# A change to a kernel

A Trainium2 kernel in Tile for eight cores. Each change is traced through the code before it is run; then its result is given, and at the end why.

## The inputs

From the reference program:

~~~python
kernel_name = 'mk_seq_preln_d1_jaxref_r4_31269d'
~~~

The reference program's inputs, by name, type and shape, before any split over the cores:

~~~text
L0_attn_hidden_states: bfloat16 [1, 2048, 1024]
L0_attn_wq: bfloat16 [1024, 1024]
L0_attn_bq: bfloat16 [1024]
L0_attn_wk: bfloat16 [1024, 1024]
L0_attn_bk: bfloat16 [1024]
L0_attn_wv: bfloat16 [1024, 1024]
L0_attn_bv: bfloat16 [1024]
L0_attn_wl: bfloat16 [1024, 1024]
L0_attn_bl: bfloat16 [1024]
L0_ffn_w1: bfloat16 [2752, 1024]
L0_ffn_w2: bfloat16 [2752, 1024]
L0_ffn_w3: bfloat16 [1024, 2752]
~~~

## The kernel

This version passes the check below.

~~~python
from contextlib import ExitStack
from concourse import bass, mybir
from concourse.masks import make_identity
F32 = mybir.dt.float32
BF16 = mybir.dt.bfloat16
FP16 = mybir.dt.float16
I16 = mybir.dt.int16
ALU = mybir.AluOpType
ACT = mybir.ActivationFunctionType
AX = mybir.AxisListType
AXES = ("core_a", "core_b", "hbm")
GROUPS = [list(range(8))]
NF4 = [-1.0, -0.6961928009986877, -0.5250730514526367, -0.39491748809814453, -0.28444138169288635,
       -0.18477343022823334, -0.09105003625154495, 0.0, 0.07958029955625534, 0.16093020141124725,
       0.24611230194568634, 0.33791524171829224, 0.44070982933044434, 0.5626170039176941,
       0.7229568362236023, 1.0]
QS = 32767.0
ACT_STEPS = [14, 0, 13, 1]
DVE_STEPS = [7, 6, 8, 5, 9, 4, 10, 3, 11, 2, 12]
W12 = [(0, 6), (6, 11), (11, 16), (16, 22)]
W3 = [(0, 0, 11), (1, 0, 7), (1, 7, 11)]
NY = 2
BATCHES = [[7, 14, 6, 8, 0, 5, 9, 4], [13, 10, 3, 1, 11, 2, 12]]
NMAX = 1536
def fp16(v):
    import struct
    return struct.unpack("e", struct.pack("e", v))[0]
def input_shard_spec():
    return {
        "L0_attn_hidden_states": (None, AXES, None),
        "L0_attn_wq": (None, AXES),
        "L0_attn_wk": (None, AXES),
        "L0_attn_wv": (None, AXES),
        "L0_ffn_w1": (None, AXES),
        "L0_ffn_w2": (None, AXES),
    }
def kernel(tc, ins, outs):
    nc = tc.nc
    x_in = ins["L0_attn_hidden_states"][0]
    wqkv = [ins["L0_attn_wq"], ins["L0_attn_wk"], ins["L0_attn_wv"]]
    bqkv = [ins["L0_attn_bq"], ins["L0_attn_bk"], ins["L0_attn_bv"]]
    w1, w2, w3 = ins["L0_ffn_w1"], ins["L0_ffn_w2"], ins["L0_ffn_w3"]
    out = outs[0]
    pid = nc.sync.partition_id()
    es = ExitStack()
    ET = mybir.EngineType
    with es:
        es.enter_context(tc.manual_schedule(engines={ET.PE, ET.Activation, ET.DVE, ET.Pool}))
        big = es.enter_context(tc.sbuf_pool(name="big", bufs=1, reuse_waits="tile"))
        const = es.enter_context(tc.sbuf_pool(name="const", bufs=1))
        qp = es.enter_context(tc.sbuf_pool(name="quant", bufs=1))
        psA = es.enter_context(tc.psum_pool(name="psA", bufs=1))
        psM = es.enter_context(tc.psum_pool(name="psM", bufs=2))
        psT = es.enter_context(tc.psum_pool(name="psT", bufs=2))
        XB = 49152
        nblk = [(t1 - t0) * 2 - (1 if t1 == 22 else 0) for t0, t1 in W12] + [j1 - j0 for _, j0, j1 in W3]
        NW = len(W12)
        NCH = len(nblk)
        wqkvT = big.tile([128, 8, 3072], BF16, name="wqkvT", offset=0)
        w12T = [None] * len(W12)
        off = XB
        for c in range(NY):
            w12T[c] = big.tile([128, 8, nblk[c] * 128], BF16, name=f"w12T{c}", offset=off)
            off += 2048 * nblk[c]
        keep = es.enter_context(tc.sbuf_pool(name="keep", bufs=1))
        apool_es = ExitStack()
        ap = apool_es.enter_context(tc.sbuf_pool(name="attn", bufs=1))
        x = ap.tile([128, 2, 1024], BF16, name="x")
        wraw = ap.tile([128, 3, 1024], BF16, name="wraw", tag="U")
        def load_w(i, eng=nc.sync):
            eng.dma_start(out=wraw[:, i, :].rearrange("p (t c) -> p t c", c=128),
                              in_=wqkv[i].rearrange("(t p) c -> p t c", p=128))
        ident = const.tile([128, 128], BF16, name="ident")
        make_identity(nc, ident[:])
        load_w(0)
        load_w(1)
        nc.sync.dma_start(out=x[:, 0, :], in_=x_in[0:128, :])
        raws = {}
        def load(c, eng):
            if c < NW:
                t0, t1 = W12[c]
                raw = qp.tile([128, NMAX], BF16, name=f"raw{c}", tag="raw", bufs=2)
                full = min(t1, 21)
                dst = raw[:, 0:(full - t0) * 256].rearrange("p (t s c) -> p t s c", s=2, c=128)
                for s, w in enumerate((w1, w2)):
                    eng.dma_start(out=dst[:, :, s, :], in_=w[t0 * 128:full * 128, :].rearrange("(t p) c -> p t c", p=128))
                    if t1 == 22:
                        eng.dma_start(out=raw[64 * s:64 * s + 64, (21 - t0) * 256:(21 - t0) * 256 + 128],
                                      in_=w[2688:2752, :])
            else:
                b, j0, j1 = W3[c - NW]
                raw = qp.tile([128, NMAX], BF16, name=f"raw{c}", tag="raw", bufs=2)
                if j1 == 11:
                    nc.vector.memset(raw[64:128, (11 - j0) * 128 - 64:(11 - j0) * 128], 0.0)
                rows = w3[bass.ds(pid * 64 + b * 512, 64), :]
                for a in range(2):
                    e = min(a * 1408 + j1 * 128, 2752)
                    s = a * 1408 + j0 * 128
                    nc.sync.dma_start(out=raw[64 * a:64 * a + 64, 0:e - s], in_=rows[:, s:e])
            raws[c] = raw
        load(0, nc.sync)
        nc.sync.dma_start(out=x[:, 1, :], in_=x_in[128:256, :])
        biasp = ap.tile([128, 3072], BF16, name="biasp")
        nc.vector.memset(biasp[:], 0.0)
        ones = const.tile([128, 128], BF16, name="ones")
        nc.vector.memset(ones[:], 1.0)
        neghalf = const.tile([128, 1], F32, name="neghalf")
        nc.gpsimd.memset(neghalf[:], -0.5)
        nbias = const.tile([128, len(ACT_STEPS)], F32, name="nbias")
        id32 = const.tile([128, 32], BF16, name="id32")
        step_w = const.tile([128, 15, 32], FP16, name="step_w")
        weight = {}
        for ks in (range(7, 15), range(6, -1, -1)):
            have = 0.0
            for k in ks:
                want = NF4[k + 1] if k >= 7 else -NF4[k]
                d = 2.0 * fp16((want - have) * 0.5)
                have += d
                weight[k] = d
        offset = 0.0
        for j, k in enumerate(ACT_STEPS):
            offset += (0.5 if k >= 7 else -0.5) * weight[k]
            nc.gpsimd.memset(nbias[:, j:j + 1], -(NF4[k] + NF4[k + 1]) * 0.5 * QS)
        def step_consts():
            for j in range(4):
                nc.vector.tensor_copy(id32[32 * j:32 * j + 32, :], ident[32 * j:32 * j + 32, 32 * j:32 * j + 32])
            for k in range(15):
                w = weight[k] * 0.5 if k in ACT_STEPS else (weight[k] if k >= 7 else -weight[k])
                nc.vector.tensor_scalar(step_w[:, k, :], id32[:], w, None, op0=ALU.mult)
        def transpose_cols(src, n, dst):
            g = 0
            while g < n:
                w = min(1024, n - g)
                pt = psT.tile([128, 1024], BF16, name="pt", tag="pt")
                for b in range(0, w, 128):
                    nc.tensor.transpose(pt[:, b:b + 128], src[:, g + b:g + b + 128], ident[:])
                nc.scalar.copy(dst[:, g:g + w], pt[:, 0:w])
                g += w
        def ln_T(src, T):
            st = ap.tile([128, 2, 6], F32, name="st", tag="st", bufs=2)
            for h in range(2):
                nc.vector.bn_stats(st[:, h, :], src[:, h * 512:(h + 1) * 512])
            mv = ap.tile([128, 2], F32, name="mv", tag="mv", bufs=2)
            nc.vector.bn_aggr(mv[:], st[:])
            rs = ap.tile([128, 1], F32, name="rs", tag="rs", bufs=2)
            nc.vector.tensor_scalar(rs[:], mv[:, 1:2], 1e-5, None, op0=ALU.add)
            nc.gpsimd.tensor_tensor(rs[:], rs[:], neghalf[:], op=ALU.pow)
            xn = ap.tile([128, 1024], BF16, name="xn", tag="xn", bufs=2)
            nc.vector.tensor_scalar(xn[:], src, mv[:, 0:1], rs[:], op0=ALU.subtract, op1=ALU.mult)
            pt = psT.tile([128, 1024], BF16, name="pt", tag="pt")
            for k in range(8):
                nc.tensor.transpose(pt[:, k * 128:(k + 1) * 128], xn[:, k * 128:(k + 1) * 128], ident[:])
            return pt
        xT = ap.tile([128, 8, 256], BF16, name="xT")
        xTv = ap.tile([128, 8, 256], BF16, name="xTv")
        col1 = ExitStack()
        cc = col1.enter_context(tc.collective(replica_groups=GROUPS, sems=3 + NY,
                                              shared_outs=[wqkvT[:]] + [w12T[c][:] for c in range(NY)]))
        def send(cc, sem, dst, src):
            inc = cc.remote_dma_broadcast_einops(dst, src, remote_sem=sem, repeat="R p f -> S p R f")
            cc.wait_inc(sem, inc, acquire=[dst])
        def share_qkv(i):
            wst = ap.tile([128, 1024], BF16, name=f"wst{i}", tag=f"wst{i}")
            transpose_cols(wraw[:, i, :], 1024, wst)
            send(cc, cc.sems[i], wqkvT[:, :, i * 1024:(i + 1) * 1024], wst[:])
        share_qkv(0)
        load_w(2, nc.scalar)
        load(1, nc.scalar)
        for i in range(3):
            nc.scalar.dma_start(out=biasp[0:1, i * 1024:(i + 1) * 1024], in_=bqkv[i][:].unsqueeze(0))
        pts = []
        for T in range(2):
            if T == 0:
                share_qkv(1)
            pt = ln_T(x[:, T, :], T)
            nc.scalar.copy(xT[:, :, T * 128:(T + 1) * 128], pt[:].rearrange("p (k t) -> p k t", k=8))
            nc.scalar.copy(
                xTv[:, :, T * 128:(T + 1) * 128].rearrange("p k (c n) -> p k c n", c=4),
                pt[:].rearrange("p (k n c) -> p k c n", k=8, c=4))
        share_qkv(2)
        step_consts()
        GATE = [0]
        qx = [None]
        hook = [lambda ready: None]
        clock = {"dve": 0.0, "pe": 0.0}
        arrive = {}
        w3T = [None] * len(W3)
        def dve(us, after_pe=False):
            if after_pe:
                clock["dve"] = max(clock["dve"], clock["pe"] + 0.2)
            clock["dve"] += us
        def pe(us, ready=0.0):
            clock["pe"] = max(clock["pe"], ready) + us
        def quant_stream():
            colls = [col1]
            cur = [cc, 3]
            def next_block(shared, sems):
                colls[0].close()
                colls[0] = ExitStack()
                cur[0] = colls[0].enter_context(tc.collective(replica_groups=GROUPS, sems=sems,
                                                              shared_outs=[t[:] for t in shared]))
                cur[1] = 0
            def wrap_up(c, tail):
                nb = nblk[c]
                dve(0.1 + 4 * ((nb + 3) // 4) * 128 / 960, after_pe=True)
                res, parts = finish(c, *tail)
                yield True
                hook[0](clock["dve"] + 0.2)
                stg = transposed(c, res, parts)
                yield from share(c, stg)
            def parts_of(c):
                nb = nblk[c]
                L = (nb + 3) // 4
                full = nb - 3 * L
                return ([(128, 0, full)] if full else []) + ([(96, full, L)] if full < L else [])
            def spread_absmax(c, A, am16):
                nb = nblk[c]
                L = (nb + 3) // 4
                for j in range(4):
                    for g in range(4):
                        m = 2 * min(L, nb - g * L)
                        if m > 0:
                            nc.tensor.matmul(A[32 * g:32 * g + 32, j, 384:384 + m], id32[32 * j:32 * j + 32, :],
                                             am16[32 * j:32 * j + 32, 2 * g * L:2 * g * L + m],
                                             start=True, stop=True, tile_position=(32 * j, 32 * g))
                ams = qp.tile([128, 24], F32, name="ams", tag="ams", bufs=2)
                views = []
                for np_, y0, y1 in parts_of(c):
                    v = ams[0:np_, 8 * y0:8 * y1].rearrange("p (j b) -> p j b", j=4)
                    nc.scalar.copy(v, A[0:np_, :, 384 + 2 * y0:384 + 2 * y1])
                    views.append(v)
                return views
            def finish(c, A, ams):
                res = qp.tile([128, 4, 384], BF16, name="res", tag="res", bufs=1)
                for (np_, y0, y1), v in zip(parts_of(c), ams):
                    nc.vector.scalar_tensor_tensor(
                        res[0:np_, :, y0 * 128:y1 * 128].rearrange("p j (b e) -> p j b e", e=64),
                        A[0:np_, :, y0 * 128:y1 * 128].rearrange("p j (b e) -> p j b e", e=64), offset,
                        v.unsqueeze(3).to_broadcast([np_, 4, 2 * (y1 - y0), 64]),
                        op0=ALU.add, op1=ALU.mult)
                return res, parts_of(c)
            def transposed(c, res, parts):
                nb = nblk[c]
                L = (nb + 3) // 4
                stg = qp.tile([128, NMAX], BF16, name="stg", tag="stg", bufs=2)
                for np_, y0, y1 in parts:
                    ng = np_ // 32
                    for y in range(y0, y1):
                        pt = psT.tile([128, 4, 128], BF16, name="pt", tag="pt")
                        for j in range(4):
                            nc.tensor.transpose(pt[:, j, 0:np_], res[0:np_, j, y * 128:y * 128 + 128],
                                                ident[0:np_, 0:np_])
                        sv = stg[:, 0:4 * L * 128].rearrange("p (g y j r) -> p y g j r", g=4, j=4, r=32)
                        nc.scalar.copy(sv[:, y, 0:ng], pt[:, :, 0:np_].rearrange("p j (g r) -> p g j r", r=32))
                        pe(0.3)
                return stg
            def share(c, stg):
                n = nblk[c] * 128
                if c == NY:
                    while GATE[0] < 2:
                        yield False
                    o = 0
                    for k in range(NY, NW):
                        w12T[k] = big.tile([128, 8, nblk[k] * 128], BF16, name=f"w12T{k}", offset=o)
                        o += 2048 * nblk[k]
                    next_block(w12T[NY:NW], NW - NY)
                if c == NW:
                    while GATE[0] < 3:
                        yield False
                    o = XB
                    for k in range(len(W3)):
                        w3T[k] = big.tile([128, 8, nblk[NW + k] * 128], BF16, name=f"w3T{k}", offset=o)
                        o += 2048 * nblk[NW + k]
                    next_block(w3T, len(W3))
                dst = w12T[c] if c < NW else w3T[c - NW]
                send(cur[0], cur[0].sems[cur[1]], dst[:], stg[:, 0:n])
                cur[1] += 1
                arrive[c] = max(clock["dve"], clock["pe"]) + 3.0 + n * 0.0057
                if c == NCH - 1:
                    colls[0].close()
            def prepare(c):
                nb = nblk[c]
                n = nb * 128
                raw = raws.pop(c)
                rv = raw[:, 0:n].rearrange("p (b e) -> p b e", e=64)
                am = qp.tile([128, NMAX // 64], BF16, name="am", tag="am", bufs=2)
                z = qp.tile([128, NMAX // 64], F32, name="z", tag="z", bufs=2)
                r = qp.tile([128, NMAX // 64], F32, name="r", tag="r", bufs=2)
                b = 2 * nb
                nc.vector.tensor_reduce(am[:, 0:b], rv, axis=AX.X, op=ALU.max, apply_absolute_value=True)
                nc.vector.tensor_scalar(z[:, 0:b], am[:, 0:b], 0.0, None, op0=ALU.is_equal)
                nc.vector.tensor_tensor(z[:, 0:b], z[:, 0:b], am[:, 0:b], op=ALU.add)
                nc.vector.reciprocal(r[:, 0:b], z[:, 0:b])
                dve(n / 960 + 0.6)
                yield True
                q = qp.tile([128, NMAX], I16, name="q", tag="q", bufs=1)
                nc.vector.scalar_tensor_tensor(
                    q[:, 0:n].rearrange("p (b e) -> p b e", e=64), rv, QS,
                    r[:, 0:b].unsqueeze(2).to_broadcast([128, b, 64]), op0=ALU.mult, op1=ALU.mult)
                dve(n / 960 + 0.1)
                if c + 2 < NCH:
                    load(c + 2, nc.sync)
                return q, am
            tail = None
            pe_end = 0.0
            for c in range(NCH):
                q, am = yield from prepare(c)
                if tail is not None:
                    yield from wrap_up(c - 1, tail)
                    tail = None
                yield True
                if c == 1:
                    while GATE[0] < 1:
                        yield False
                nb = nblk[c]
                n = nb * 128
                L = (nb + 3) // 4
                A = psA.tile([128, 4, 512], F32, name="acc", tag="A")
                ams = spread_absmax(c, A, am)
                done = 0
                nd = na = 0
                clock["dve"] = max(clock["dve"], pe_end)
                for batch in BATCHES:
                    masks = []
                    for k in batch:
                        b = (NF4[k] + NF4[k + 1]) * 0.5 * QS
                        if k in ACT_STEPS:
                            pool, tag, bufs = (qp, "sg", 3) if na < 3 or c < 2 else (qx[0], "sgx", 1)
                            m = pool.tile([128, NMAX], FP16, name="sg", tag=tag, bufs=bufs)
                            j = ACT_STEPS.index(k)
                            nc.scalar.activation(m[:, 0:n], q[:, 0:n], ACT.Sign, bias=nbias[:, j:j + 1], scale=1.0)
                            na += 1
                        else:
                            pool, tag, bufs = (qp, "m", 6) if nd < 6 or c < 2 else (qx[0], "mx", 5)
                            m = pool.tile([128, NMAX], FP16, name="m", tag=tag, bufs=bufs)
                            nc.vector.tensor_scalar(m[:, 0:n], q[:, 0:n], b, None,
                                                    op0=ALU.is_gt if k >= 7 else ALU.is_le)
                            dve(n / 3840 + 0.07)
                            nd += 1
                        masks.append((k, m))
                    yield True
                    hook[0](clock["dve"] + 0.4)
                    for kk, mm in masks:
                        for j in range(4):
                            for g in range(4):
                                w = 128 * min(L, nb - g * L)
                                if w > 0:
                                    nc.tensor.matmul(A[32 * g:32 * g + 32, j, 0:w],
                                                     step_w[32 * j:32 * j + 32, kk, :],
                                                     mm[32 * j:32 * j + 32, g * L * 128:g * L * 128 + w],
                                                     start=(done == 0), stop=(done == 14),
                                                     tile_position=(32 * j, 32 * g))
                        done += 1
                    pe(0.2 + len(masks) * (0.02 + L * 0.06), clock["dve"] + 0.4)
                    yield True
                pe_end = clock["pe"]
                tail = (A, ams)
                if c == 0:
                    yield from wrap_up(0, tail)
                    tail = None
            yield from wrap_up(NCH - 1, tail)
        stream = quant_stream()
        over = [False]
        def step():
            try:
                return next(stream)
            except StopIteration:
                over[0] = True
                return False
        def pump(us):
            t = clock["dve"] + us
            while not over[0] and clock["dve"] < t:
                if not step():
                    return
        x1 = keep.tile([128, 2, 1024], F32, name="x1")
        x2T = keep.tile([128, 8, 256], BF16, name="x2T")
        def proj(T, i):
            y = ap.tile([128, 1024], BF16, name=f"qkv{T}{i}", tag=f"wst{i}" if T else f"qkv{i}")
            for h in range(2):
                pm = psM.tile([128, 512], F32, name="pm", tag="pm")
                o = i * 1024 + h * 512
                for k in range(8):
                    lhs = (xTv if i == 2 else xT)[:, k, T * 128:(T + 1) * 128]
                    nc.tensor.matmul(pm[:], lhs, wqkvT[:, k, o:o + 512], start=(k == 0), stop=False)
                nc.tensor.matmul(pm[:], ones[:], biasp[:, o:o + 512], start=False, stop=True)
                nc.scalar.copy(y[:, h * 512:(h + 1) * 512], pm[:])
            return y
        def to_heads(i, y):
            if i < 2:
                t = ap.tile([128, 32, 32], BF16, name=f"hd{i}", tag=f"hd{i}", bufs=2 - i)
                nc.vector.transpose(t[:].rearrange("p i h -> p h i"), y[:].rearrange("p (h d) -> p h d", d=32))
            else:
                t = ap.tile([128, 32, 33], BF16, name="vT", tag="vT")
                nc.gpsimd.memset(t[:, :, 32:33], 1.0)
                nc.vector.transpose(t[:, :, 0:32].rearrange("p n d -> p d n"), y[:].rearrange("p (t d) -> p d t", d=32))
            return t
        def scores(qT, kT):
            S = psA.tile([128, 4, 512], F32, name="S", tag="A")
            for i in range(32):
                c, i4 = i % 4, i // 4
                for j in range(4):
                    nc.tensor.matmul(S[32 * c:32 * c + 32, j, i4 * 32:i4 * 32 + 32],
                                     qT[32 * j:32 * j + 32, i, :], kT[32 * j:32 * j + 32, i, :],
                                     start=True, stop=True, tile_position=(32 * j, 32 * c))
            return S
        def softmax(S):
            Sv = S[:, :, 0:256].rearrange("p j (i t) -> p j i t", t=32)
            mx = ap.tile([128, 4, 8], F32, name="mx", tag="mx")
            nc.vector.tensor_reduce(mx[:], Sv, axis=AX.X, op=ALU.max)
            sp = ap.tile([128, 3072], BF16, name="sp", tag="U")
            sd = sp[:, 0:2048].bitcast(F32)
            P = sp[:, 2048:3072]
            nc.vector.tensor_tensor(sd.rearrange("p (j i t) -> p j i t", j=4, t=32), Sv,
                                    mx[:].unsqueeze(3).to_broadcast([128, 4, 8, 32]), op=ALU.subtract)
            nc.scalar.activation(P, sd, ACT.Exp, scale=32.0 ** -0.5)
            return P
        def context(PT, vT):
            O = psA.tile([128, 4, 512], F32, name="O", tag="A")
            for i4 in range(8):
                for j in range(4):
                    n = 8 * j + i4
                    for c in range(4):
                        nc.tensor.matmul(O[32 * j:32 * j + 32, c, i4 * 33:i4 * 33 + 33],
                                         PT[32 * c:32 * c + 32, n, :], vT[32 * c:32 * c + 32, n, :],
                                         start=True, stop=True, tile_position=(32 * c, 32 * j))
            return O
        def normalize(O):
            Ov = O[:, :, 0:264].rearrange("p c (i e) -> p c i e", e=33)
            rz = ap.tile([128, 4, 8], F32, name="rz", tag="rz")
            nc.vector.reciprocal(rz[:], Ov[:, :, :, 32])
            ctx = ap.tile([128, 32, 32], BF16, name="ctx", tag="ctx")
            nc.vector.tensor_tensor(ctx[:].rearrange("p (i c) d -> p c i d", c=4), Ov[:, :, :, 0:32],
                                    rz[:].unsqueeze(3).to_broadcast([128, 4, 8, 32]), op=ALU.mult)
            return ctx
        def x1T(T, ctx):
            ctxT = ap.tile([128, 1024], BF16, name="ctxT", tag="ctxT")
            nc.vector.transpose(ctxT[:].rearrange("p (h d) -> p d h", d=32), ctx[:].rearrange("p m d -> p d m"))
            nc.vector.tensor_tensor(x1[:, T, :], x[:, T, :], ctxT[:], op=ALU.add)
        def transposeP(P):
            PT = ap.tile([128, 32, 32], BF16, name="PT", tag="PT")
            nc.vector.transpose(PT[:].rearrange("p a b -> p (a b)"), P)
            return PT
        def steps(k):
            for _ in range(k):
                step()
        steps(2)
        q0 = proj(0, 0)
        steps(3)
        qT = to_heads(0, q0)
        q1 = proj(1, 0)
        steps(2)
        k0 = proj(0, 1)
        qT1 = to_heads(0, q1)
        while 0 not in arrive:
            step()
        kT = to_heads(1, k0)
        v0 = proj(0, 2)
        S0 = scores(qT, kT)
        k1 = proj(1, 1)
        P0 = softmax(S0)
        steps(1)
        PT = transposeP(P0)
        vT = to_heads(2, v0)
        v1 = proj(1, 2)
        O0 = context(PT, vT)
        kT = to_heads(1, k1)
        ctx0 = normalize(O0)
        S1 = scores(qT1, kT)
        x1T(0, ctx0)
        P1 = softmax(S1)
        ln2a = ln_T(x1[:, 0, :], 0)
        nc.scalar.copy(x2T[:, :, 0:128], ln2a[:].rearrange("p (k t) -> p k t", k=8))
        PT = transposeP(P1)
        vT = to_heads(2, v1)
        O1 = context(PT, vT)
        steps(1)
        ctx1 = normalize(O1)
        GATE[0] = 1
        x1T(1, ctx1)
        ln2b = ln_T(x1[:, 1, :], 1)
        nc.scalar.copy(x2T[:, :, 128:256], ln2b[:].rearrange("p (k t) -> p k t", k=8))
        steps(2)
        GATE[0] = 2
        apool_es.close()
        ap2 = es.enter_context(tc.sbuf_pool(name="ffn", bufs=1, reuse_waits="tile"))
        hT = ap2.tile([128, 22, 256], BF16, name="hT")
        qx[0] = ap2
        clock["dve"] = clock["pe"] = 0.0
        for c in arrive:
            arrive[c] = 0.0
        pend = []
        def mults():
            m, t, sl, gu, ready = pend.pop(0)
            clock["dve"] = max(clock["dve"], ready)
            nc.vector.tensor_tensor(hT[0:m, t, :], sl[0:m], gu[0:m, 1, :], op=ALU.mult)
            dve(0.35)
        def due():
            while pend and pend[0][4] <= clock["dve"]:
                mults()
        def fill_until(ready):
            while not over[0] and not (ready() and clock["pe"] <= clock["dve"] + 1.5):
                if not step():
                    break
                due()
        def ffn1_tile(c, t):
            t0, t1 = W12[c]
            m = 128 if t < 21 else 64
            o = (t - t0) * 256
            if len(pend) >= 2:
                mults()
            gu = psM.tile([128, 2, 256], F32, name="gu", tag="pm")
            for s in range(2):
                for k in range(8):
                    nc.tensor.matmul(gu[0:m, s, :], w12T[c][:, k, o + s * m:o + s * m + m], x2T[:, k, :],
                                     start=(k == 0), stop=(k == 7))
            pe(2.15, arrive[c])
            sl = ap2.tile([128, 256], F32, name="sl", tag="sl", bufs=3)
            nc.scalar.activation(sl[0:m], gu[0:m, 0, :], ACT.Silu)
            pend.append((m, t, sl, gu, clock["pe"] + 0.8))
        tiles = [(c, t) for c in range(NW) for t in range(*W12[c])]
        def arrived(c, slack=0.5):
            return c in arrive and arrive[c] <= max(clock["dve"], clock["pe"]) + slack
        def next_tile():
            c, t = tiles.pop(0)
            ffn1_tile(c, t)
            due()
            if not any(c < NY for c, _ in tiles):
                GATE[0] = 3
        def filler(ready):
            while tiles and clock["pe"] + 0.5 < ready and arrived(tiles[0][0], 0.0):
                next_tile()
        hook[0] = filler
        while tiles:
            fill_until(lambda: not tiles or arrived(tiles[0][0]))
            if tiles:
                next_tile()
        while pend:
            mults()
        ys = {}
        ysb = ap2.tile([128, 2, 2, 512], BF16, name="ysb")
        def ffn2(k, Ts=(0, 1)):
            b, j0, j1 = W3[k]
            if j0 == 0:
                ys[b] = [psM.tile([128, 512], F32, name=f"y{b}{T}", tag="pm") for T in range(2)]
            for j in range(j0, j1):
                fill_until(lambda: arrived(NW + k))
                for a in range(2):
                    t = 11 * a + j
                    m = 128 if t < 21 else 64
                    for T in Ts:
                        nc.tensor.matmul(
                            ys[b][T][:], hT[0:m, t, T * 128:(T + 1) * 128],
                            w3T[k][0:m, :, (j - j0) * 128 + a * 64:(j - j0) * 128 + a * 64 + 64],
                            start=(j == 0 and a == 0), stop=(j == 10 and a == 1))
                pe(0.54 * len(Ts), arrive[NW + k])
        def add_residual(b, T):
            nc.vector.tensor_tensor(ysb[:, b, T, :], x1[:, T, b * 512:(b + 1) * 512], ys[b][T][:], op=ALU.add)
        ffn2(0)
        for T in range(2):
            add_residual(0, T)
        ffn2(1)
        while not over[0]:
            step()
        every = [big.tile([128, 8, 512], BF16, name=f"every{i}", offset=8192 * i) for i in range(4)]
        with tc.collective(replica_groups=GROUPS, sems=4, shared_outs=[e[:] for e in every]) as cc2:
            for b in range(2):
                for T in range(2):
                    i = 2 * b + T
                    if b == 1:
                        ffn2(2, (T,))
                        add_residual(1, T)
                    send(cc2, cc2.sems[i], every[i][:], ysb[:, b, T, :])
                    ov = out[0].rearrange("(r T p) (b e) -> b T p r e", r=8, T=2, b=2)[b, T]
                    for h in range(2):
                        eng = nc.sync if h == 0 else nc.scalar
                        eng.dma_start(out=ov[:, 4 * h:4 * h + 4], in_=every[i][:, 4 * h:4 * h + 4])
~~~

## The check

Each version is built for the chip and then run in the instruction-level simulator with its race detector on. The run must end, and the outputs must be finite and agree with the reference within bounds. A version can fail by a data race, a semaphore race, a deadlock, NaN or inf, wrong values, a read of memory that it has not written, or a refusal by the build. The simulator fills memory that was never written with NaN and refuses most reads of bytes that still belong to an earlier tile. Tile gives a tile its slot at its first write; tiles of one tag take their slots in the order in which the code first writes them, while other ready work may be reordered; a deadlock over slots is found when the kernel is built.

## Change 1, to the kernel above

~~~diff
--- before.py
+++ after.py
@@ -98,7 +98,6 @@
                     s = a * 1408 + j0 * 128
                     nc.sync.dma_start(out=raw[64 * a:64 * a + 64, 0:e - s], in_=rows[:, s:e])
             raws[c] = raw
-        load(0, nc.sync)
         nc.sync.dma_start(out=x[:, 1, :], in_=x_in[128:256, :])
         biasp = ap.tile([128, 3072], BF16, name="biasp")
         nc.vector.memset(biasp[:], 0.0)
@@ -136,7 +135,7 @@
                     nc.tensor.transpose(pt[:, b:b + 128], src[:, g + b:g + b + 128], ident[:])
                 nc.scalar.copy(dst[:, g:g + w], pt[:, 0:w])
                 g += w
-        def ln_T(src, T):
+        def layernorm(src):
             st = ap.tile([128, 2, 6], F32, name="st", tag="st", bufs=2)
             for h in range(2):
                 nc.vector.bn_stats(st[:, h, :], src[:, h * 512:(h + 1) * 512])
@@ -147,6 +146,8 @@
             nc.gpsimd.tensor_tensor(rs[:], rs[:], neghalf[:], op=ALU.pow)
             xn = ap.tile([128, 1024], BF16, name="xn", tag="xn", bufs=2)
             nc.vector.tensor_scalar(xn[:], src, mv[:, 0:1], rs[:], op0=ALU.subtract, op1=ALU.mult)
+            return xn
+        def tokT(xn):
             pt = psT.tile([128, 1024], BF16, name="pt", tag="pt")
             for k in range(8):
                 nc.tensor.transpose(pt[:, k * 128:(k + 1) * 128], xn[:, k * 128:(k + 1) * 128], ident[:])
@@ -163,21 +164,28 @@
             wst = ap.tile([128, 1024], BF16, name=f"wst{i}", tag=f"wst{i}")
             transpose_cols(wraw[:, i, :], 1024, wst)
             send(cc, cc.sems[i], wqkvT[:, :, i * 1024:(i + 1) * 1024], wst[:])
+        def put_xT(T, xn):
+            pt = tokT(xn)
+            nc.scalar.copy(xT[:, :, T * 128:(T + 1) * 128], pt[:].rearrange("p (k t) -> p k t", k=8))
+            return pt
+        def put_xTv(T):
+            nc.scalar.copy(
+                xTv[:, :, T * 128:(T + 1) * 128].rearrange("p k (c n) -> p k c n", c=4),
+                xT[:, :, T * 128:(T + 1) * 128].rearrange("p k (n c) -> p k c n", c=4))
         share_qkv(0)
+        xn0 = layernorm(x[:, 0, :])
+        share_qkv(1)
+        load(0, nc.scalar)
         load_w(2, nc.scalar)
+        put_xT(0, xn0)
+        xn1 = layernorm(x[:, 1, :])
+        put_xT(1, xn1)
+        share_qkv(2)
+        put_xTv(0)
+        put_xTv(1)
         load(1, nc.scalar)
         for i in range(3):
             nc.scalar.dma_start(out=biasp[0:1, i * 1024:(i + 1) * 1024], in_=bqkv[i][:].unsqueeze(0))
-        pts = []
-        for T in range(2):
-            if T == 0:
-                share_qkv(1)
-            pt = ln_T(x[:, T, :], T)
-            nc.scalar.copy(xT[:, :, T * 128:(T + 1) * 128], pt[:].rearrange("p (k t) -> p k t", k=8))
-            nc.scalar.copy(
-                xTv[:, :, T * 128:(T + 1) * 128].rearrange("p k (c n) -> p k c n", c=4),
-                pt[:].rearrange("p (k n c) -> p k c n", k=8, c=4))
-        share_qkv(2)
         step_consts()
         GATE = [0]
         qx = [None]
@@ -235,7 +243,7 @@
                 for (np_, y0, y1), v in zip(parts_of(c), ams):
                     nc.vector.scalar_tensor_tensor(
                         res[0:np_, :, y0 * 128:y1 * 128].rearrange("p j (b e) -> p j b e", e=64),
-                        A[0:np_, :, y0 * 128:y1 * 128].rearrange("p j (b e) -> p j b e", e=64), offset,
+                        A[0:np_, :, y0 * 128:y1 * 128].rearrange("p j (b e) -> p j b e", e=64), offset if c else 0.0,
                         v.unsqueeze(3).to_broadcast([np_, 4, 2 * (y1 - y0), 64]),
                         op0=ALU.add, op1=ALU.mult)
                 return res, parts_of(c)
@@ -293,7 +301,8 @@
                 nc.vector.reciprocal(r[:, 0:b], z[:, 0:b])
                 dve(n / 960 + 0.6)
                 yield True
-                q = qp.tile([128, NMAX], I16, name="q", tag="q", bufs=1)
+                pool, tag = (qp, "q") if c < 2 or c % 2 else (qx[0], "qx")
+                q = pool.tile([128, NMAX], I16, name="q", tag=tag, bufs=1)
                 nc.vector.scalar_tensor_tensor(
                     q[:, 0:n].rearrange("p (b e) -> p b e", e=64), rv, QS,
                     r[:, 0:b].unsqueeze(2).to_broadcast([128, b, 64]), op0=ALU.mult, op1=ALU.mult)
@@ -309,14 +318,9 @@
                     yield from wrap_up(c - 1, tail)
                     tail = None
                 yield True
-                if c == 1:
-                    while GATE[0] < 1:
-                        yield False
                 nb = nblk[c]
                 n = nb * 128
                 L = (nb + 3) // 4
-                A = psA.tile([128, 4, 512], F32, name="acc", tag="A")
-                ams = spread_absmax(c, A, am)
                 done = 0
                 nd = na = 0
                 clock["dve"] = max(clock["dve"], pe_end)
@@ -324,7 +328,12 @@
                     masks = []
                     for k in batch:
                         b = (NF4[k] + NF4[k + 1]) * 0.5 * QS
-                        if k in ACT_STEPS:
+                        if k in ACT_STEPS and c == 0:
+                            m = qp.tile([128, NMAX], FP16, name="sg", tag="sg", bufs=3)
+                            nc.vector.tensor_scalar(m[:, 0:n], q[:, 0:n], b, 2.0 if k >= 7 else -2.0,
+                                                    op0=ALU.is_gt if k >= 7 else ALU.is_le, op1=ALU.mult)
+                            dve(n / 3840 + 0.07)
+                        elif k in ACT_STEPS:
                             pool, tag, bufs = (qp, "sg", 3) if na < 3 or c < 2 else (qx[0], "sgx", 1)
                             m = pool.tile([128, NMAX], FP16, name="sg", tag=tag, bufs=bufs)
                             j = ACT_STEPS.index(k)
@@ -339,6 +348,11 @@
                             nd += 1
                         masks.append((k, m))
                     yield True
+                    if done == 0:
+                        while c == 1 and GATE[0] < 1:
+                            yield False
+                        A = psA.tile([128, 4, 512], F32, name="acc", tag="A")
+                        ams = spread_absmax(c, A, am)
                     hook[0](clock["dve"] + 0.4)
                     for kk, mm in masks:
                         for j in range(4):
@@ -374,9 +388,10 @@
                     return
         x1 = keep.tile([128, 2, 1024], F32, name="x1")
         x2T = keep.tile([128, 8, 256], BF16, name="x2T")
-        def proj(T, i):
-            y = ap.tile([128, 1024], BF16, name=f"qkv{T}{i}", tag=f"wst{i}" if T else f"qkv{i}")
-            for h in range(2):
+        def proj(T, i, halves=(0, 1), y=None):
+            if y is None:
+                y = ap.tile([128, 1024], BF16, name=f"qkv{T}{i}", tag=f"wst{i}" if T else f"qkv{i}")
+            for h in halves:
                 pm = psM.tile([128, 512], F32, name="pm", tag="pm")
                 o = i * 1024 + h * 512
                 for k in range(8):
@@ -443,43 +458,47 @@
         def steps(k):
             for _ in range(k):
                 step()
+        q0 = proj(0, 0)
         steps(2)
-        q0 = proj(0, 0)
-        steps(3)
         qT = to_heads(0, q0)
+        steps(1)
         q1 = proj(1, 0)
         steps(2)
         k0 = proj(0, 1)
         qT1 = to_heads(0, q1)
+        steps(1)
+        kT = to_heads(1, k0)
+        steps(1)
+        S0 = scores(qT, kT)
+        v0 = proj(0, 2)
         while 0 not in arrive:
             step()
-        kT = to_heads(1, k0)
-        v0 = proj(0, 2)
-        S0 = scores(qT, kT)
         k1 = proj(1, 1)
         P0 = softmax(S0)
         steps(1)
         PT = transposeP(P0)
         vT = to_heads(2, v0)
-        v1 = proj(1, 2)
         O0 = context(PT, vT)
+        v1 = proj(1, 2, (0,))
+        ctx0 = normalize(O0)
         kT = to_heads(1, k1)
-        ctx0 = normalize(O0)
         S1 = scores(qT1, kT)
+        proj(1, 2, (1,), v1)
         x1T(0, ctx0)
         P1 = softmax(S1)
-        ln2a = ln_T(x1[:, 0, :], 0)
-        nc.scalar.copy(x2T[:, :, 0:128], ln2a[:].rearrange("p (k t) -> p k t", k=8))
+        xn0 = layernorm(x1[:, 0, :])
         PT = transposeP(P1)
         vT = to_heads(2, v1)
         O1 = context(PT, vT)
+        pt0 = tokT(xn0)
+        nc.scalar.copy(x2T[:, :, 0:128], pt0[:].rearrange("p (k t) -> p k t", k=8))
         steps(1)
         ctx1 = normalize(O1)
         GATE[0] = 1
         x1T(1, ctx1)
-        ln2b = ln_T(x1[:, 1, :], 1)
-        nc.scalar.copy(x2T[:, :, 128:256], ln2b[:].rearrange("p (k t) -> p k t", k=8))
-        steps(2)
+        xn1 = layernorm(x1[:, 1, :])
+        pt1 = tokT(xn1)
+        nc.scalar.copy(x2T[:, :, 128:256], pt1[:].rearrange("p (k t) -> p k t", k=8))
         GATE[0] = 2
         apool_es.close()
         ap2 = es.enter_context(tc.sbuf_pool(name="ffn", bufs=1, reuse_waits="tile"))
~~~

### Trace

**Step 1. Hunks in order.**
- H1: `load(0, nc.sync)` is removed from before the second x load.
- H2, H3: `ln_T` becomes `layernorm` (tags st, mv, rs, xn) and `tokT` (psT tag pt).
- H4: new `put_xT` and `put_xTv`. xTv is now copied from xT in SBUF. The opening is reordered, with `load(0, nc.scalar)` after `share_qkv(1)`.
- H5: `finish` adds `offset if c else 0.0`.
- H6: q goes to tag qx in `qx[0]` for even c ≥ 2.
- H7, H9: the acc tile, `spread_absmax` and the gate test move behind the first batch of masks.
- H8: block 0 builds its four ACT_STEPS masks on VectorE with values 0 or ±2.
- H10: `proj` takes `halves` and `y`.
- H11: the main sequence is reordered. `steps(2)` goes, `tokT(xn0)` moves after O1, and v1 is built in two halves.

**Step 2. load(0).** Does anything read raw0 before its load? The first reader is `prepare(0)`, in the first `step()`, after the whole opening. raw has two slots: raw0 and raw1 take them without waiting. `load(2, nc.sync)` is written after block 0's q, the last reader of raw0. The biasp DMAs still follow `nc.vector.memset(biasp[:], 0.0)`.

**Step 3. layernorm and tokT.** Both return what the next call takes: `return xn`, then `return pt`. There are four calls, with two slots for xn. The third xn (x1, T=0) is consumed by `tokT(xn0)` before the fourth is written. Each psT tile is copied out before a third is taken: share 0, share 1, put_xT(0), put_xT(1), share 2.

**Step 4. xTv.** Does the new source give the same permutation? The old one was `"p (k n c) -> p k c n"` with k=8, c=4: source column 128k + 4n + c. The new source is xT's 128 columns of T as `"p k (n c) -> p k c n"`, so element (k, c, n) is xT[k, 128T + 4n + c], which `put_xT` wrote from pt column 128k + 4n + c. The columns are identical, both bf16. Both `put_xT` calls precede both `put_xTv` calls, and Tile tracks the read through SBUF. `proj(0, 2)` reads xTv much later.

**Step 5. Block 0 arithmetic.** `step_w` holds 0.5·w for ACT_STEPS. For k = 14, 13 the mask is 2·[q>b], giving w·[q>b]. The old form, 0.5w·sign + 0.5w, gives the same. For k = 0, 1 the mask is −2·[q≤b], giving −w·[q≤b]. The old form was 0.5w·sign − 0.5w, which is 0 above b and −w below. With offset 0.0 for c = 0 the sums agree, and ±2 is exact in fp16. The two-immediate form feeds one SBUF input and one SBUF output, legal on VectorE. `offset` still applies for c ≥ 1, where the Sign masks remain.

**Step 6. Mask slots, block 0.** The first batch [7,14,6,8,0,5,9,4] takes six m and two sg. The second takes five m and two sg. sg has three slots, so k=1 waits for k=14's matmuls. Are these earlier in program order? Yes: batch one's matmuls are emitted before batch two's masks, and PE needs only batch one's masks for them.

**Step 7. Generator stops, with the A slot in mind.** For c=0:
- stop 1: reduce and reciprocal;
- stop 2: q and load(2);
- stop 3: batch-one masks;
- stop 4: acc written and batch-one matmuls;
- stop 5: batch-two masks;
- stop 6: batch-two matmuls;
- stop 7: `finish`, acc's last reader;
- stop 8: transposes, share, `arrive[0]`, first part of `prepare(1)`.

The main code runs `steps(2)` (1, 2), `steps(1)` (3), `steps(2)` (4, 5), `steps(1)` (6), `steps(1)` (7), then `S0 = scores(qT, kT)`. Could S, also tag A with bufs=1, be written before acc's last reader is issued? That could deadlock. The count says no: stop 7 is just before S0, and exactly seven stops have run. The `while 0 not in arrive` loop runs stop 8.

**Step 8. Block 1 and the gate.** `steps(1)` after P0 is stop 9: q of block 1 and load(3). The `steps(1)` after O1 is stop 10: block 1's first masks, touching no A. The next advance meets `while c == 1 and GATE[0] < 1`. It comes from `fill_until`, after GATE is 2 and `normalize(O1)` has been written. Thus acc of block 1 follows O1's readers. Later blocks run `wrap_up(c - 1, tail)` before acc of c, so the single slot is freed first.

**Step 9. Late absmax.** am has two slots. Block c+2 writes am only in `prepare(c+2)`, after block c's `spread_absmax`. Its matmuls still precede the mask matmuls with `start=(done == 0)`, so has_written bits are cleared in the same order. Each j has its own bank, so different row tiles never write one bank, as the Trainium skill's PSUM page requires.

**Step 10. qx.** Is `qx[0]` still None for c=2? With `steps(2)` removed, no stop runs between GATE=1 and `qx[0] = ap2`, and c=2 begins only after block 1's batches. Tag q is then reused at c = 3, 5 and tag qx at 4, 6, after the previous masks are written. Space: ap2 becomes 11264 + 3072 + 15360 + 3072 + 4096 + 3072 = 39936 bytes, below the roughly 55.9 KB that attn held in the same region.

**Step 11. Attention tiles with one slot.** A order: S0, softmax reads; O0, `normalize(O0)` reads; S1, softmax; O1, normalize. Each reader is written before the next tile. kT of T=1 (hd1, one slot) follows S0's matmuls; vT of T=1 follows O0; PT and U follow likewise. v1: half 0 is written, then `proj(1, 2, (1,), v1)` fills the same tile's other half, before `to_heads(2, v1)`. Nothing else takes tag wst2 between, and psM tiles are each copied at once.

**Step 12. FFN entry.** x2T's first half is now copied after O1, still before any `ffn1_tile`. With GATE=2 the share of c=2 does not stall. If c=4 stalls on GATE 3, `arrive` already holds 0 to 3, so `next_tile` drains the early tiles and sets it. The sends on col1 keep the order qkv 0, 1, 2, then blocks 0, 1, matching sems 0 to 4. How `wait_inc` is realised is not printed, but its calls are unaltered.

**Step 13. Weighing.** No fault emerged. The riskiest access is S0's first write to the A slot after block 0's acc. The seventh step, written just before `S0 = scores(qT, kT)`, closes it. The block 0 scaling balances with `offset if c else 0.0`. The forecast is a pass, with residual risk in the unseen collective code.

Verdict before the run: it passes the check (chance of passing: 88 in 100).

### Result

The version passed the check.

## Why change 1 passed

A near version deadlocked:

~~~text
concourse.bass_interp.DeadlockException: Deadlock detected!
Tile pt_225 (needed by I-226, InstMatmult from kernel.py::135) is waiting for a slot of tag 'pt' (without tag= or offset=, a tile's tag is its name) of pool 'psT' (bufs=2); all of that tag's slots are held by pt_194, pt_214.
If the tiles on a line above must be live at the same time, raise bufs= for their tag or give some of them another tag.
Core 0, ins I-227, InstMatmult from kernel.py::135 deadlocked waiting for instruction I-226, InstMatmult from kernel.py::135 to start in instruction I-227
[cut]
~~~

From that version to this one:

~~~diff
--- before.py
+++ after.py
@@ -169,8 +169,8 @@
             nc.scalar.copy(xT[:, :, T * 128:(T + 1) * 128], pt[:].rearrange("p (k t) -> p k t", k=8))
             return pt
-        def put_xTv(T, pt):
+        def put_xTv(T):
             nc.scalar.copy(
                 xTv[:, :, T * 128:(T + 1) * 128].rearrange("p k (c n) -> p k c n", c=4),
-                pt[:].rearrange("p (k n c) -> p k c n", k=8, c=4))
+                xT[:, :, T * 128:(T + 1) * 128].rearrange("p k (n c) -> p k c n", c=4))
         share_qkv(0)
         xn0 = layernorm(x[:, 0, :])
@@ -178,10 +178,10 @@
         load(0, nc.scalar)
         load_w(2, nc.scalar)
-        pt0 = put_xT(0, xn0)
+        put_xT(0, xn0)
         xn1 = layernorm(x[:, 1, :])
-        pt1 = put_xT(1, xn1)
+        put_xT(1, xn1)
         share_qkv(2)
-        put_xTv(0, pt0)
-        put_xTv(1, pt1)
+        put_xTv(0)
+        put_xTv(1)
         load(1, nc.scalar)
         for i in range(3):
~~~

The easiest place to break is the opening's `pt` tag in `psT`, which has `bufs=2`. `share_qkv(2)` takes a third tile after `put_xT(0, xn0)` and `put_xT(1, xn1)`. It gets a slot because each earlier tile's last reader, the `nc.scalar.copy(xT[...], pt[:]...)` in `put_xT`, is written before it. `put_xTv` then reads `xT`, which holds the same bf16 columns, so it holds no PSUM slot.

The near version read `pt` itself in `put_xTv(T, pt)`, called after `share_qkv(2)`. Both slots stayed held for copies written later. `share_qkv(2)`'s transposes needed pt_225, and its own scalar copy stood ahead of the `put_xTv` copies in the written order of the Activation engine. That engine is listed in `manual_schedule`, and the deadlock shows that the copies were not moved forward. The message says this: pt_225, needed by I-226, waits while pt_194 and pt_214 hold all slots. Its `kernel.py::135` is the `nc.tensor.transpose(pt[:, b:b + 128], ...)` line of `transpose_cols`, by the line count in the change's second hunk, and only `share_qkv` calls that function. `share_qkv(2)` is the only such call with two `pt` tiles before it that still await a reader, so the two held tiles are those of `put_xT`.

The deciding rule: a tag has `bufs` slots, as the message shows; a tile takes one at its first write, as the check's text says; and Tile releases it only after all accesses to that tile. The kernel before the change was protected by making both copies from `pt` before `share_qkv(2)`.

The trace in hindsight. The forecast was right. Step 3 decided it: "Each psT tile is copied out before a third is taken". Step 4 supplied the other half, the copy from `xT` with identical columns. The trace never joined the two, and step 13 named the A slot as the riskiest access; the near run shows `pt` was at least as tight. The seven stops before `S0`, the 39936 bytes and the mask counts all recount correctly. Step 12 left `wait_inc` unseen; it only declares a count and itself holds no engine, and this core's later reads and writes of the tile in `acquire=` wait for that count, so the moved sends cannot stall an engine there. The pass settles the A slot, `qx` and block 0 scaling doubts for the simulator; a chip was not run.

To carry over. When a change moves a second read of a PSUM tile past other work that takes the same tag, count the tiles of that tag still awaiting a reader against `bufs`. A copy taken from an SBUF twin of the data removes that hold.
